# A change to a kernel

A Trainium2 kernel in raw Bass for eight cores. Each change is traced through the code before it is run; then its result is given, and at the end why.

## The inputs

From the reference program:

~~~python
kernel_name = 'mk_seq_postln_d1_jaxref_1024_7bf56a'
~~~

The reference program's inputs, by name, type and shape, before any split over the cores:

~~~text
L0_attn_h: float32 [8, 4096, 1024]
L0_attn_W_dkv: float32 [1024, 128]
L0_attn_b_dkv: float32 [128]
L0_attn_W_dq: float32 [1024, 128]
L0_attn_b_dq: float32 [128]
L0_attn_W_uk: float32 [128, 768]
L0_attn_b_uk: float32 [768]
L0_attn_W_uv: float32 [128, 1024]
L0_attn_b_uv: float32 [1024]
L0_attn_W_uq: float32 [128, 768]
L0_attn_b_uq: float32 [768]
L0_attn_W_qr: float32 [128, 256]
L0_attn_b_qr: float32 [256]
L0_attn_W_kr: float32 [1024, 256]
L0_attn_b_kr: float32 [256]
L0_attn_W_o: float32 [1024, 1024]
L0_attn_b_o: float32 [1024]
L0_ffn_kernel: float32 [1024, 1024]
L0_ffn_bias: float32 [1024]
L0_ffn_a: float32 [1024, 16]
L0_ffn_b: float32 [16, 1024]
~~~

## The kernel

This version passes the check below. Parts that the changes do not touch are left out, as marked.

~~~python
import numpy as np
import ml_dtypes
import concourse.bass as bass
import concourse.mybir as mybir
from concourse.bass_utils import run_bass_kernel_spmd
from contextlib import ExitStack
F32 = mybir.dt.float32
BF16 = mybir.dt.bfloat16
AF = mybir.ActivationFunctionType
ALU = mybir.AluOpType
AX = mybir.AxisListType
bfdt = ml_dtypes.bfloat16
D = 1024
H = 16
NP = H // 2
RANK = 16
MAGIC = 12582912.0
def _host_layout(inp, S):
    f32 = np.float32
    W_uq = np.asarray(inp["L0_attn_W_uq"], f32)
    W_uk = np.asarray(inp["L0_attn_W_uk"], f32)
    b_uq = np.asarray(inp["L0_attn_b_uq"], f32)
# ... lines 23 to 27 left out
    def cat_nope(W, b):
        Wc = np.zeros((W.shape[0], 128 * NP), f32)
        bc = np.zeros((128, NP), f32)
        for p in range(NP):
            Wc[:, 128 * p + 0:128 * p + 48] = W[:, 96 * p:96 * p + 48]
            Wc[:, 128 * p + 64:128 * p + 112] = W[:, 96 * p + 48:96 * p + 96]
            bc[0:48, p] = b[96 * p:96 * p + 48]
            bc[64:112, p] = b[96 * p + 48:96 * p + 96]
        return Wc, bc
    Wq_cat, bq_cat = cat_nope(W_uq, b_uq)
    Wk_cat, bk_cat = cat_nope(W_uk, b_uk)
    def jm(Wr, br):
        Wj = np.zeros((Wr.shape[0], 256), f32)
        bj = np.zeros((128, 2), f32)
        for h in range(16):
            for j in range(8):
                for blk in range(2):
                    Wj[:, 128 * blk + 16 * j + h] = Wr[:, 16 * h + 8 * blk + j]
                    bj[16 * j + h, blk] = br[16 * h + 8 * blk + j]
        return Wj, bj
# ... lines 48 to 78 left out
        a_l=np.asarray(inp["L0_ffn_a"], f32),
    )
SEMS = (
    "ld_small", "ld_buv", "ld_wdkv", "ld_wdq", "ld_wkr", "ld_wk", "ld_wuv", "ld_wq", "ld_tail",
    "ld_ht0", "ld_ht1", "ld_ht2", "ld_ht3", "ld_tabk", "ld_tabq", "st_cq0", "st_cq1", "st_rk",
    "ld_krot", "ld_cq", "st_rqa", "st_rqc",
    "ld_qr0", "ld_qr1", "ld_qr2", "ld_qr3", "ld_qr4", "ld_qr5", "ld_qr6", "ld_qr7",
    "ld_rec", "st_wo", "st_wf", "ld_wj0", "ld_wj1", "st_max", "ld_max",
    "ld_wo0", "ld_wo1", "ld_wo2", "ld_wo3", "ld_wf0", "ld_wf1", "ld_wf2", "ld_wf3", "ld_wfk",
    "ld_x0", "ld_x1", "st_x0", "st_x1", "st_out0", "st_out1",
    "ld_xe0", "ld_xe1", "ld_xe2", "ld_xe3", "st_end",
    "init", "bias_in", "x1b_done", "bias_e",
    "mm_ckv", "mm_cq", "mm_kr", "mm_kn", "mm_v", "s_done", "pv_done", "mm_misc",
    "mm_oe", "tr_e", "mm_ze", "mm_fe",
    "ev_ckv", "ev_cq", "ev_kr", "ev_kn", "exp_done", "ln_act", "x1b_e", "x1t_e", "fin_e", "lnr_e",
    "rope_k", "ev_v", "rope_q", "ev_misc", "den_free", "rec_done", "nrm_done", "ln_dve",
    "wj_free", "wq1", "wqz", "wscl", "add_e", "bn_e", "mv_e", "x1_e", "z_e", "nb_e",
)
def build_program(S):
    NQT = S // 512
    NKC = S // 128
    NSP = S // 512
    NPAIR = NQT * NP
    NG = NPAIR * NKC
    TU = NP * NKC
    LAST = NQT - 1
    nc = bass.Bass("TRN2", target_bir_lowering=False)
    dr = {}
    def din(name, shape, dt=F32):
        dr[name] = nc.dram_tensor(name, list(shape), dt, kind="ExternalInput").ap()
    din("h", (S, D))
# ... lines 110 to 133 left out
    out_d = nc.dram_tensor("out", [S, D], F32, kind="ExternalOutput").ap()
    def scratch(name, shape, dt):
        return nc.dram_tensor(name, list(shape), dt, kind="Internal").ap()
# ... lines 137 to 143 left out
    sbt = nc.alloc_sbuf_tensor
    Ksb = sbt("Ksb", [128, NP * S], BF16)
    Vsb = sbt("Vsb", [128, NKC * 1024], BF16)
    Qsb = sbt("Qsb", [128, NP * 512], BF16)
    Psb = sbt("Psb", [128, 4096], BF16)
    osb = sbt("osb", [128, 2 * NP * 512], BF16)
    wbuf = sbt("wbuf", [128, 8192], BF16)
    X = sbt("X", [128, 2048], F32)
    x1b = sbt("x1b", [128, 1024], BF16)
    wq_sb = sbt("wq_sb", [128, 1024], BF16)
    wqr_sb = sbt("wqr_sb", [128, 256], BF16)
    a_sb = sbt("a_sb", [128, 128], BF16)
    bpad_sb = sbt("bpad_sb", [128, 1024], BF16)
    bo_sb = sbt("bo_sb", [128, 1024], BF16)
    bf_sb = sbt("bf_sb", [128, 1024], BF16)
    ident_sb = sbt("ident_sb", [128, 128], BF16)
    ones_sb = sbt("ones_sb", [128, 32], BF16)
    cq_sb = sbt("cq_sb", [128, 512], BF16)
    cos_sb = sbt("cos_sb", [128, 512], BF16)
    sin_sb = sbt("sin_sb", [128, 512], BF16)
    qra = sbt("qra", [128, 512], BF16)
    qrs = sbt("qrs", [128, 512], BF16)
    qrc = sbt("qrc", [128, 512], BF16)
    rec = sbt("rec", [128, 256], F32)
    rbc = sbt("rbc", [128, 512], F32)
    zb_sb = sbt("zb_sb", [128, 128], BF16)
    bdkv_sb = sbt("bdkv_sb", [128, 1], F32)
    bdq_sb = sbt("bdq_sb", [128, 1], F32)
    bqc_sb = sbt("bqc_sb", [128, NP], F32)
    bkc_sb = sbt("bkc_sb", [128, NP], F32)
    bqr_sb = sbt("bqr_sb", [128, 2], F32)
    bkr_sb = sbt("bkr_sb", [128, 2], F32)
    eps_sb = sbt("eps_sb", [128, 1], F32)
    bns = sbt("bns", [128, 12], F32)
    mv = sbt("mv", [128, 2], F32)
    lnv = sbt("lnv", [128, 1], F32)
    rstd = sbt("rstd", [128, 1], F32)
    gmax = sbt("gmax", [128, 9], F32)
    scl = sbt("scl", [128, 3], F32)
    wjs = sbt("wjs", [128, 4 * 32], F32)
    assert nc.sbuf_bytes_remaining >= 0
    PS = nc.alloc_psum_tensor("PS", [128, 4096], F32)
    PSb = PS.ap().bitcast(BF16)
    def bank(b):
        return PS[:, 512 * b:512 * (b + 1)]
    def Xh(n, half):
        return X[:, 1024 * (n % 2) + 512 * half:1024 * (n % 2) + 512 * (half + 1)]
    def Xt(n):
        return X[:, 1024 * (n % 2):1024 * (n % 2 + 1)]
    def osb_pair(qt, p):
        o = 4096 * (qt % 2) + 512 * p
        return osb[:, o:o + 512]
    def osb_tok(qt, sub, c):
        o = 4096 * (qt % 2) + 512 * c + 128 * sub
        return osb[:, o:o + 128]
    def osb_sub(qt, sub):
        o = 4096 * (qt % 2)
        return osb[:, o:o + 4096].rearrange("p (c t) -> p c t", t=512)[
            :, :, 128 * sub:128 * (sub + 1)]
# ... lines 203 to 214 left out
    XE = [KsbF[:, 4096 + 1024 * i:4096 + 1024 * (i + 1)] for i in range(4)]
# ... lines 216 to 219 left out
    events = []
    def at(tile, t, st):
        events.append((tile * 256 + t, len(events), st))
    for qt in range(LAST):
        T = qt + 1
        ap_t = {}
        t = 10.0
        for sub in range(4):
# ... lines 228 to 233 left out
            at(T, e + 2, ("la", qt, 1, sub))
            at(T, e + 4, ("ap", qt, 1, sub))
            ap_t[sub] = e + 4
            at(T, e + 11.7, ("tr", qt, sub))
        t = 116.0
        for sub in range(4):
            at(T, t, ("z", qt, sub))
            t += 2.7
            for i in range(8):
                at(T, t, ("f", qt, sub, i // 4, i % 4))
                if sub == 3 and i >= 4:
                    at(T, t + 0.1, ("wo", qt, i % 4))
                t += 2.7
            e = t - 2.7
            at(T, e + 2, ("la", qt, 2, sub))
            at(T, e + 4, ("ap", qt, 2, sub))
            ap_t[4 + sub] = e + 4
        for n in range(8):
            at(T, ap_t[n - 2] + 4 if n >= 2 else 1.0 + n, ("xl", qt, 1 + n // 4, n % 4))
    for qt in range(1, NQT):
        T = qt - 1
        at(T, 99.0, ("qr", qt, 0))
        at(T, 101.0, ("qr", qt, 1))
        at(T, 103.0, ("rope", qt))
        for p in range(3):
            at(T, 106.0 + 2.5 * p, ("qp", qt, p))
        for p in range(3, 7):
            at(T, 222.0 + 4 * (p - 3) + (2 if p == 6 else 0), ("qp", qt, p))
        at(T + 1, 4.0, ("qp", qt, 7))
    for j in range(16):
        t = 16 + 7 * j if j < 8 else 96 + 10 * (j - 8)
        at(0, t, ("wj", j))
        at(0, (16 + 7 * (j - 2) if j < 10 else 96 + 10 * (j - 10)) + 2 if j >= 2 else 0.5, ("wl", j))
    at(0, 82, ("ws", 0))
    for c in range(4):
        at(0, 1.0, ("wo", -1, c))
    events.sort()
    bg_at = {}
    misc_no = {}
    n_misc = 0
    for k in range(2):
        misc_no["qr", 0, k] = n_misc
        n_misc += 1
    for p in range(NP):
        misc_no["qp", 0, p] = n_misc
        n_misc += 1
    for tm, _, st in events:
        g = int(tm) // 256 * TU + int((tm % 256) * TU / 256)
        bg_at.setdefault(min(g, NG - 1), []).append(st)
    for g in sorted(bg_at):
        for st in bg_at[g]:
            if st[0] in ("qr", "qp", "tr", "z") or (st[0] in ("o", "f") and st[4] == 3):
                misc_no[st] = n_misc
                n_misc += 1
    def misc_of(st):
        return misc_no[st[:4] + (3,)] if st[0] in ("o", "f") else misc_no[st]
    def ln_no(qt, ph, sub):
        return 8 * qt + 4 * (ph - 1) + sub
    ep_at = {}
    for P in range(NPAIR):
        for k, off in enumerate((1, 1, 1 + max(1, NKC // 5))):
            ep_at.setdefault(min((P + 1) * NKC + off, NG), []).append((P, k))
    with ExitStack() as ctx:
        sem = {n: ctx.enter_context(nc.semaphore(n)) for n in SEMS}
        block = ctx.enter_context(nc.Block())
        ld_ht = [sem["ld_ht%d" % b] for b in range(4)]
        st_cq = (sem["st_cq0"], sem["st_cq1"])
        ld_qr = [sem["ld_qr%d" % p] for p in range(8)]
        ld_wj = (sem["ld_wj0"], sem["ld_wj1"])
        ld_wo = [sem["ld_wo%d" % c] for c in range(4)]
        ld_wf = [sem["ld_wf%d" % c] for c in range(4)]
        ld_x = (sem["ld_x0"], sem["ld_x1"])
        st_x = (sem["st_x0"], sem["st_x1"])
        st_out = (sem["st_out0"], sem["st_out1"])
        ld_xe = [sem["ld_xe%d" % i] for i in range(4)]
        @block.sync
        def _(sp):
            for nm, dst in (("ident", ident_sb), ("bdkv", bdkv_sb), ("bdq", bdq_sb),
                            ("bq_cat", bqc_sb), ("bk_cat", bkc_sb),
                            ("bqr_jm", bqr_sb), ("bkr_jm", bkr_sb)):
                sp.dma_start(out=dst[:, :], in_=dr[nm]).then_inc(sem["ld_small"], 16)
            def tables_k(s):
                if s:
                    sp.wait_ge(sem["rope_k"], 5 * s)
                sp.dma_start(out=kcos, in_=dr["cosT"][:, 512 * s:512 * (s + 1)]
                             ).then_inc(sem["ld_tabk"], 16)
                sp.dma_start(out=ksin, in_=dr["sinT"][:, 512 * s:512 * (s + 1)]
                             ).then_inc(sem["ld_tabk"], 16)
            def q_step(st):
                qt, par = st[1], st[1] % 2
                tau = 512 * qt
                if st[0] == "qr" and st[2] == 0:
                    sp.wait_ge(st_cq[par], 16 * (qt // 2 + 1))
                    if qt:
                        sp.wait_ge(sem["mm_misc"], misc_no["qp", qt - 1, 7] + 1)
                        sp.wait_ge(sem["rope_q"], 5 * qt)
                    sp.dma_start(out=cq_sb[:, :], in_=cq_scr[:, tau:tau + 512]
                                 ).then_inc(sem["ld_cq"], 16)
                    sp.dma_start(out=cos_sb[:, :], in_=dr["cosT"][:, tau:tau + 512]
                                 ).then_inc(sem["ld_tabq"], 16)
                    sp.dma_start(out=sin_sb[:, :], in_=dr["sinT"][:, tau:tau + 512]
                                 ).then_inc(sem["ld_tabq"], 16)
                if st[0] == "rope":
                    sp.wait_ge(sem["ev_misc"], misc_no["qr", qt, 1] + 1)
                    sp.dma_start(out=rotq_scr[128:256, 512 * par:512 * (par + 1)],
                                 in_=qrc[:, :]).then_inc(sem["st_rqc"], 16)
                    sp.wait_ge(sem["rope_q"], 5 * qt + 5)
                    sp.dma_start(out=rotq_scr[0:128, 512 * par:512 * (par + 1)],
                                 in_=qra[:, :]).then_inc(sem["st_rqa"], 16)
                if st[0] == "qp":
                    p = st[2]
                    sp.wait_ge(sem["st_rqc"], 16 * (qt + 1))
                    sp.wait_ge(sem["st_rqa"], 16 * (qt + 1))
                    sp.wait_ge(sem["ev_misc"], misc_no[st] + 1)
                    for r0, hh in ((48, 2 * p), (112, 2 * p + 1)):
                        src = rotq_scr[:, 512 * par:512 * (par + 1)].rearrange(
                            "(b j s) c -> b j s c", b=2, j=8)[:, :, hh:hh + 1, :].rearrange(
                            "b j s c -> (b j s) c")
                        sp.dma_start(out=Qsb[r0:r0 + 16, 512 * p:512 * (p + 1)], in_=src
                                     ).then_inc(ld_qr[p], 16)
            Q0 = [("qr", 0, 0), ("qr", 0, 1), ("rope", 0)] + [("qp", 0, p) for p in range(NP)]
            tables_k(0)
            for s in range(NSP):
                tau = 512 * s
                sp.wait_ge(sem["ev_kr"], 2 * s + 2)
                sp.dma_start(out=rotk_scr[128:256, tau:tau + 512], in_=krc
                             ).then_inc(sem["st_rk"], 16)
                sp.wait_ge(sem["ev_cq"], s + 1)
                sp.dma_start(out=cq_scr[:, tau:tau + 512], in_=cqst[s % 2]
                             ).then_inc(st_cq[s % 2], 16)
                sp.wait_ge(sem["rope_k"], 5 * s + 5)
                sp.dma_start(out=rotk_scr[0:128, tau:tau + 512], in_=kra
                             ).then_inc(sem["st_rk"], 16)
                if s + 1 < NSP:
                    tables_k(s + 1)
                if s == 1:
                    q_step(Q0[0])
                sp.wait_ge(sem["st_rk"], 32 * (s + 1))
                sp.wait_ge(sem["ev_kn"], 8 * (s + 1))
                for r0, odd in ((48, 0), (112, 1)):
                    src = rotk_scr[:, tau:tau + 512].rearrange(
                        "(bj p two) c -> bj p two c", p=NP, two=2)[:, :, odd, :]
                    dst = Ksb[r0:r0 + 16, 0:NP * S].rearrange("r (p c) -> r p c", c=S)[
                        :, :, tau:tau + 512]
                    sp.dma_start(out=dst, in_=src).then_inc(sem["ld_krot"], 16)
                if s == 2:
                    for st in Q0[1:]:
                        q_step(st)
            def ep_step(P, k):
                if k == 1:
                    sp.wait_ge(sem["rec_done"], P + 1)
                    if P:
                        sp.wait_ge(sem["nrm_done"], P)
                    for hh in range(2):
                        for q in range(2):
                            for r in range(2):
                                sp.dma_start(
                                    out=rbc[64 * hh + 32 * r:64 * hh + 32 * (r + 1),
                                            256 * q:256 * (q + 1)],
                                    in_=rec[64 * hh + 32 * q:64 * hh + 32 * (q + 1), :]
                                ).then_inc(sem["ld_rec"], 16)
            def tail_step(st):
                if st[0] == "xl":
                    qt, ph, sub = st[1:]
                    n = ln_no(qt, ph, sub)
                    if n < 2:
                        sp.wait_ge(sem["wqz"], 8)
                    elif (n - 2) % 8 < 4:
                        sp.wait_ge(st_x[n % 2], 16 * (2 * ((n - 2) // 8) + (n - 2) % 4 // 2 + 1))
                        sp.wait_ge(sem["x1b_done"], 4 * ((n - 2) // 8) + (n - 2) % 4 + 1)
                    else:
                        sp.wait_ge(st_out[n % 2], 16 * (2 * ((n - 2) // 8) + (n - 2) % 4 // 2 + 1))
                    if ph == 1:
                        src = dr["h"][512 * qt + 128 * sub:512 * qt + 128 * (sub + 1), :]
                    else:
                        sp.wait_ge(st_x[sub % 2], 16 * (2 * qt + sub // 2 + 1))
                        src = x1_scr[128 * sub:128 * (sub + 1), :]
                    sp.dma_start(out=Xt(n), in_=src).then_inc(ld_x[n % 2], 16)
                if st[0] == "ap":
                    qt, ph, sub = st[1:]
                    n = ln_no(qt, ph, sub)
                    sp.wait_ge(sem["ln_dve"], 4 * n + 4)
                    if ph == 1:
                        sp.dma_start(out=x1_scr[128 * sub:128 * (sub + 1), :], in_=Xt(n)
                                     ).then_inc(st_x[n % 2], 16)
                    else:
                        sp.dma_start(out=out_d[512 * qt + 128 * sub:512 * qt + 128 * (sub + 1), :],
                                     in_=Xt(n)).then_inc(st_out[n % 2], 16)
                if st[0] == "wl":
                    j = st[1]
                    if j >= 10:
                        sp.wait_ge(sem["wqz"], j - 9)
                    elif j >= 2:
                        sp.wait_ge(sem["wj_free"], j - 1)
                    else:
                        sp.wait_ge(sem["mm_kr"], 2 * NSP)
                        sp.wait_ge(sem["mm_cq"], NSP)
                    sp.dma_start(out=Xt(j), in_=dr["W_ffn"][128 * (j % 8):128 * (j % 8 + 1), :]
                                 ).then_inc(ld_wj[j % 2], 16)
                if st[0] == "ws":
                    sp.wait_ge(sem["wscl"], 1)
                    sp.dma_start(out=max_scr[0:1, :], in_=gmax[:, 8:9]).then_inc(sem["st_max"], 16)
                    sp.wait_ge(sem["st_max"], 16)
                    sp.dma_start(out=wjs[:, :], in_=max_scr[0:1, :].partition_broadcast(128)
                                 ).then_inc(sem["ld_max"], 16)
                if st[0] == "wj" and st[1] >= 8:
                    c = st[1] - 8
                    sp.wait_ge(sem["wqz"], c + 1)
                    sp.dma_start(out=wf_p[:, 1024 * c:1024 * (c + 1)], in_=x1b[:, :]
                                 ).then_inc(sem["st_wf"], 16)
            for g in range(NG + 1):
                for P, k in ep_at.get(g, ()):
                    ep_step(P, k)
                for st in bg_at.get(g, ()):
                    if st[0] in ("qr", "qp", "rope"):
                        q_step(st)
                    else:
                        tail_step(st)
                if g == wfk_at:
                    sp.wait_ge(sem["s_done"], wfk_at)
                    for c in range(4):
                        sp.wait_ge(sem["st_wf"], 128)
                        sp.dma_start(out=wfk[:, 2048 * c:2048 * (c + 1)],
                                     in_=wf_p[:, 2048 * c:2048 * (c + 1)]
                                     ).then_inc(sem["ld_wfk"], 16)
                if g == xe_at:
                    sp.wait_ge(sem["s_done"], xe_at)
                    for i in range(4):
                        sp.dma_start(out=XE[i], in_=dr["h"][512 * LAST + 128 * i:
                                                            512 * LAST + 128 * (i + 1), :]
# ... lines 464 to 474 left out
        def _(gp):
            gp.dma_start(out=wdkv_sb, in_=dr["W_dkv"].rearrange("(c p) n -> p c n", p=128)
                         ).then_inc(sem["ld_wdkv"], 16)
            def load_h(s):
                b = s % 4
                if s >= 4:
                    gp.wait_ge(sem["mm_cq"], s - 3)
                if s >= 2:
                    gp.wait_ge(ld_ht[(s - 2) % 4], 32 * ((s - 2) // 4 + 1))
                for k in range(2):
                    gp.dma_start(
                        out=hTb[b][:, 2048 * k:2048 * (k + 1)].rearrange("p (c t) -> p c t", t=512),
                        in_=dr["hT"][512 * k:512 * (k + 1), 512 * s:512 * (s + 1)].rearrange(
                            "(c p) t -> p c t", p=128)).then_inc(ld_ht[b], 16)
# ... lines 489 to 502 left out
            gp.memset(zb_sb[:, :], 0.0).then_inc(sem["init"], 1)
            gp.memset(ones_sb[:, :], 1.0).then_inc(sem["init"], 1)
            for s in range(2, NSP):
                load_h(s)
# ... lines 507 to 511 left out
            for half in range(2):
# ... lines 513 to 515 left out
                ).then_inc(sem["st_wo"], 16)
            gp.wait_ge(sem["rope_k"], 5 * NSP)
            gp.dma_start(out=bo_sb[:, :], in_=dr["b_o"].partition_broadcast(128)
                         ).then_inc(sem["ld_tail"], 16)
            gp.dma_start(out=bf_sb[:, :], in_=dr["b_ffn"].partition_broadcast(128)
                         ).then_inc(sem["ld_tail"], 16)
            def tail_step(st):
                if st[0] == "xl":
                    qt, ph, sub = st[1:]
                    n = ln_no(qt, ph, sub)
                    if n == 0:
                        gp.wait_ge(sem["ld_tail"], 64)
                    gp.wait_ge(ld_x[n % 2], 16 * (n // 2 + 1))
                    gp.tensor_tensor(Xt(n), Xt(n), (bo_sb if ph == 1 else bf_sb)[:, :], op=ALU.add
                                     ).then_inc(sem["bias_in"], 1)
                if st[0] == "ap" and st[2] == 1:
                    qt, ph, sub = st[1:]
                    n = ln_no(qt, ph, sub)
                    gp.wait_ge(sem["ln_dve"], 4 * n + 4)
                    if n == 0:
                        gp.wait_ge(sem["st_wf"], 128)
                    elif sub:
                        gp.wait_ge(sem["mm_misc"], misc_no["tr", qt, sub - 1] + 1)
                    else:
                        gp.wait_ge(sem["mm_misc"], misc_no["tr", qt - 1, 3] + 1)
                    gp.tensor_copy(x1b[:, :], Xt(n)).then_inc(sem["x1b_done"], 1)
                if st[0] == "wo":
                    qt, c = st[1:]
                    if qt < 0:
                        gp.wait_ge(sem["st_wo"], 32)
                        gp.wait_ge(sem["mm_cq"], NSP)
                    else:
                        gp.wait_ge(sem["mm_misc"], misc_no["f", qt, 3, 1, 3] + 1)
                    gp.dma_start(out=wbuf[:, 2048 * c:2048 * (c + 1)],
                                 in_=wo_p[:, 2048 * c:2048 * (c + 1)]).then_inc(ld_wo[c], 16)
                if st[0] == "wf":
                    qt, c = st[1:]
                    gp.wait_ge(sem["st_wf"], 128)
                    gp.wait_ge(sem["mm_misc"], misc_no["o", qt, 3, 1, 3] + 1)
                    gp.dma_start(out=wbuf[:, 2048 * c:2048 * (c + 1)],
                                 in_=wf_p[:, 2048 * c:2048 * (c + 1)]).then_inc(ld_wf[c], 16)
            for g in range(NG):
                for st in bg_at.get(g, ()):
                    tail_step(st)
            gp.wait_ge(sem["pv_done"], NG)
            gp.memset(Vsb[:, 4096:4608], 0.0).then_inc(sem["init"], 1)
            for i in range(4):
                gp.wait_ge(ld_xe[i], 16)
                gp.wait_ge(sem["ld_tail"], 64)
                gp.tensor_tensor(XE[i], XE[i], bo_sb[:, :], op=ALU.add).then_inc(sem["bias_e"], 1)
            for i in range(4):
                gp.wait_ge(sem["x1_e"], i + 1)
                gp.tensor_tensor(XE[i], XE[i], bf_sb[:, :], op=ALU.add).then_inc(sem["bias_e"], 1)
        @block.tensor
        def _(pe):
            def q_step(st):
                qt = st[1]
                n = misc_no[st] if st[0] != "rope" else 0
                if st[0] == "qr":
                    blk = st[2]
                    if blk == 0:
                        pe.wait_ge(sem["ld_cq"], 16 * (qt + 1))
                        if qt == 0:
                            pe.wait_ge(sem["ld_wq"], 32)
                            pe.wait_ge(sem["ev_v"], 24)
                    if n:
                        pe.wait_ge(sem["ev_misc"], n)
                    pe.matmul(bank(7), wqr_sb[:, 128 * blk:128 * (blk + 1)], cq_sb[:, :]
                              ).then_inc(sem["mm_misc"], 1)
                if st[0] == "qp":
                    p = st[2]
                    pe.wait_ge(sem["ev_misc"], n)
                    pe.matmul(bank(7), wq_sb[:, 128 * p:128 * (p + 1)], cq_sb[:, :]
                              ).then_inc(sem["mm_misc"], 1)
            for s in range(NSP):
# ... lines 591 to 623 left out
                if s == 3:
                    pe.wait_ge(sem["ev_misc"], 10)
                for k in range(8):
                    if 8 * s + k >= 2:
# ... lines 628 to 631 left out
                    if 8 * s + k >= 2:
                        pe.wait_ge(sem["ev_v"], 8 * s + k - 1)
                    pe.matmul(bank(6 + half), ckv[:, 128 * i:128 * (i + 1)],
                              wuv_sb[:, 512 * half:512 * (half + 1)]).then_inc(sem["mm_v"], 1)
# ... lines 636 to 640 left out
            def tail_step(st):
                qt = st[1]
                if st[0] == "o":
                    sub, half, c2 = st[2:]
                    if c2 == 0:
                        pe.wait_ge(sem["ev_misc"], misc_of(st))
                    for c in (2 * c2, 2 * c2 + 1):
                        if sub == 0 and half == 0:
                            pe.wait_ge(sem["nrm_done"], NP * qt + c + 1)
                            if c % 2 == 0:
                                pe.wait_ge(ld_wo[c2], 16 * (qt + 1))
                        m = pe.matmul(bank(7), osb_tok(qt, sub, c),
                                      wbuf[:, 1024 * c + 512 * half:1024 * c + 512 * (half + 1)],
                                      start=(c == 0), stop=(c == 7))
                    if c2 == 3:
                        m.then_inc(sem["mm_misc"], 1)
                if st[0] == "tr":
                    sub = st[2]
                    pe.wait_ge(sem["ev_misc"], misc_no[st])
                    pe.wait_ge(sem["x1b_done"], 4 * qt + sub + 1)
                    for c in range(8):
                        t = pe.transpose(PSb[:, 7168 + 128 * c:7168 + 128 * (c + 1)],
                                         x1b[:, 128 * c:128 * (c + 1)], ident_sb[:, :])
                    t.then_inc(sem["mm_misc"], 1)
                if st[0] == "z":
                    sub = st[2]
                    pe.wait_ge(sem["ev_misc"], misc_no[st])
                    if qt == 0 and sub == 0:
                        pe.wait_ge(sem["ld_tail"], 64)
                    for c in range(8):
                        m = pe.matmul(PS[0:16, 3584:3712], a_sb[:, 16 * c:16 * (c + 1)],
                                      osb_tok(qt, sub, c), start=(c == 0), stop=(c == 7))
                    m.then_inc(sem["mm_misc"], 1)
                if st[0] == "f":
                    sub, half, c2 = st[2:]
                    if c2 == 0:
                        pe.wait_ge(sem["ev_misc"], misc_of(st))
                    if sub == 0 and half == 0:
                        pe.wait_ge(ld_wf[c2], 16 * (qt + 1))
                    for c in (2 * c2, 2 * c2 + 1):
                        pe.matmul(bank(7), osb_tok(qt, sub, c),
                                  wbuf[:, 1024 * c + 512 * half:1024 * c + 512 * (half + 1)],
                                  start=(c == 0), stop=False)
                    if c2 == 3:
                        pe.matmul(bank(7), zb_sb[:, :], bpad_sb[:, 512 * half:512 * (half + 1)],
                                  start=False, stop=True).then_inc(sem["mm_misc"], 1)
            def scores(g):
                qt, p, kc = g // TU, (g // NKC) % NP, g % NKC
                b0 = 1024 * (g % 2)
                if g == 0:
                    pe.wait_ge(sem["ev_ckv"], NSP)
                    pe.wait_ge(sem["ev_cq"], NSP)
                    pe.wait_ge(sem["ev_kr"], 2 * NSP)
                    pe.wait_ge(sem["ev_kn"], 8 * NSP)
                    pe.wait_ge(sem["ev_v"], 8 * NSP)
                    pe.wait_ge(sem["ld_krot"], 32 * NSP)
                if g >= 2:
                    pe.wait_ge(sem["exp_done"], g - 1)
                if kc == 0:
                    pe.wait_ge(ld_qr[p], 32 * (qt + 1))
                pe.matmul(PS[:, b0:b0 + 512], Ksb[0:64, S * p + 128 * kc:S * p + 128 * (kc + 1)],
                          Qsb[0:64, 512 * p:512 * (p + 1)], tile_position=(0, 0))
                pe.matmul(PS[:, b0 + 512:b0 + 1024],
                          Ksb[64:128, S * p + 128 * kc:S * p + 128 * (kc + 1)],
                          Qsb[64:128, 512 * p:512 * (p + 1)], tile_position=(64, 0)
                          ).then_inc(sem["s_done"], 1)
            def values(g):
                P, p, kc = g // NKC, (g // NKC) % NP, g % NKC
                first, last = kc == 0, kc == NKC - 1
                b0 = 2048 + 512 * (P % 2)
                p0 = 1024 * (g % 4)
                pe.wait_ge(sem["exp_done"], g + 1)
                if first and P >= 2:
                    pe.wait_ge(sem["nrm_done"], P - 1)
                for hh in range(2):
                    v0 = 1024 * kc + 128 * p + 64 * hh
                    pe.matmul(PS[64 * hh:64 * (hh + 1), b0:b0 + 512], Vsb[:, v0:v0 + 64],
                              Psb[:, p0 + 512 * hh:p0 + 512 * (hh + 1)], start=first, stop=last)
                if g == 0:
                    pe.wait_ge(sem["init"], 3)
                if first and P:
                    pe.wait_ge(sem["den_free"], P)
                for j in range(4):
                    m = pe.matmul(PS[32 * j:32 * (j + 1), 3072:3328], ones_sb[:, :],
                                  Psb[:, p0 + 256 * j:p0 + 256 * (j + 1)], start=first, stop=last)
                m.then_inc(sem["pv_done"], 1)
            for g in range(NG):
                scores(g)
                if g >= 2:
                    values(g - 2)
                for st in bg_at.get(g, ()):
                    if st[0] in ("qr", "qp"):
                        q_step(st)
                    else:
                        tail_step(st)
            values(NG - 2)
            values(NG - 1)
            pe.wait_ge(sem["exp_done"], NG)
            pe.wait_ge(sem["ev_misc"], n_misc)
            for i in range(4):
                for half in range(2):
                    for c in range(8):
                        if i == 0 and half == 0:
                            pe.wait_ge(sem["nrm_done"], NP * LAST + c + 1)
                            if c % 2 == 0:
                                pe.wait_ge(ld_wo[c // 2], 16 * (LAST + 1))
                        m = pe.matmul(bank(2 * i + half), osb_tok(LAST, i, c),
                                      wbuf[:, 1024 * c + 512 * half:1024 * c + 512 * (half + 1)],
                                      start=(c == 0), stop=(c == 7))
                    m.then_inc(sem["mm_oe"], 1)
            def turn(i):
                pe.wait_ge(sem["x1b_e"], i + 1)
                pe.wait_ge(sem["add_e"], 2 * i + 2)
                for c in range(8):
                    t = pe.transpose(PSb[:, 2048 * i + 128 * c:2048 * i + 128 * (c + 1)],
                                     x1be[i][:, 128 * c:128 * (c + 1)], ident_sb[:, :])
                t.then_inc(sem["tr_e"], 1)
            def lora(i):
                b0 = 1024 * i + 512
                pe.wait_ge(sem["x1t_e"], i + 1)
                for c in range(8):
                    m = pe.matmul(PS[0:16, b0:b0 + 128], a_sb[:, 16 * c:16 * (c + 1)],
                                  osb_tok(LAST, i, c), start=(c == 0), stop=(c == 7))
                m.then_inc(sem["mm_ze"], 1)
            def ffn(i):
                if i == 0:
                    pe.wait_ge(sem["ld_wfk"], 64)
                for half in range(2):
# ... lines 769 to 776 left out
                    pe.matmul(bank(2 * i + half), zbe[i], bpad_sb[:, 512 * half:512 * (half + 1)],
                              start=False, stop=True).then_inc(sem["mm_fe"], 1)
            for i in range(5):
                if i < 4:
# ... lines 781 to 785 left out
        def _(act):
# ... lines 787 to 812 left out
            def tail_step(st):
                if st[0] == "la":
                    n = ln_no(*st[1:])
                    act.wait_ge(sem["ln_dve"], 4 * n + 3)
                    act.activation(lnv[:, :], mv[:, 1:2], AF.Ln, bias=eps_sb[:, 0:1]
                                   ).then_inc(sem["ln_act"], 1)
                    act.wait_ge(sem["ln_act"], 2 * n + 1)
                    act.activation(rstd[:, :], lnv[:, :], AF.Exp, scale=-0.5
                                   ).then_inc(sem["ln_act"], 1)
            for g in range(NG):
                act.wait_ge(sem["s_done"], g + 1)
                if g >= 4:
                    act.wait_ge(sem["pv_done"], g - 3)
                if g == 0:
                    act.wait_ge(sem["init"], 3)
# ... lines 828 to 833 left out
            def inv_std(i, ph):
                c0 = 16 * ph
                n = 4 * ph + i
                act.wait_ge(sem["mv_e"], n + 1)
                act.activation(cell[i][:, c0 + 14:c0 + 15], cell[i][:, c0 + 13:c0 + 14], AF.Ln,
                               bias=eps_sb[:, 0:1]).then_inc(sem["lnr_e"], 1)
                act.wait_ge(sem["lnr_e"], 2 * n + 1)
                act.activation(cell[i][:, c0 + 15:c0 + 16], cell[i][:, c0 + 14:c0 + 15], AF.Exp,
                               scale=-0.5).then_inc(sem["lnr_e"], 1)
# ... lines 843 to 863 left out
        def _(dve):
            def rotate(a, sw, cos, sin, name, n0):
                dve.tensor_copy(sw[0:64, :], a[64:128, :]).then_inc(sem[name], 1)
                dve.tensor_copy(sw[64:128, :], a[0:64, :]).then_inc(sem[name], 1)
                dve.wait_ge(sem[name], n0 + 2)
                dve.tensor_tensor(a, a, cos, op=ALU.mult).then_inc(sem[name], 1)
                dve.tensor_tensor(sw, sw, sin, op=ALU.mult).then_inc(sem[name], 1)
                dve.wait_ge(sem[name], n0 + 4)
                dve.tensor_tensor(a, a, sw, op=ALU.add).then_inc(sem[name], 1)
            def q_step(st):
                qt = st[1]
                if st[0] == "qr":
                    blk = st[2]
                    dve.wait_ge(sem["mm_misc"], misc_no[st] + 1)
                    if qt:
                        dve.wait_ge(sem["st_rqc" if blk else "st_rqa"], 16 * qt)
                    if qt == 0 and blk == 0:
                        dve.wait_ge(sem["ld_small"], 16 * 7)
                    dve.tensor_scalar((qrc if blk else qra)[:, :], bank(7), bqr_sb[:, blk:blk + 1],
                                      None, op0=ALU.add).then_inc(sem["ev_misc"], 1)
                if st[0] == "rope":
                    dve.wait_ge(sem["ld_tabq"], 32 * (qt + 1))
                    dve.wait_ge(sem["ev_misc"], misc_no["qr", qt, 0] + 1)
                    if qt:
                        dve.wait_ge(sem["rope_q"], 5 * qt)
                    rotate(qra[:, :], qrs[:, :], cos_sb[:, :], sin_sb[:, :], "rope_q", 5 * qt)
                if st[0] == "qp":
                    p = st[2]
                    dve.wait_ge(sem["mm_misc"], misc_no[st] + 1)
                    if qt:
                        dve.wait_ge(sem["s_done"], ((qt - 1) * NP + p + 1) * NKC)
                    dve.tensor_scalar(Qsb[:, 512 * p:512 * (p + 1)], bank(7), bqc_sb[:, p:p + 1],
                                      None, op0=ALU.add).then_inc(sem["ev_misc"], 1)
            for s in range(NSP):
                dve.wait_ge(sem["ev_kr"], 2 * s + 1)
                dve.wait_ge(sem["ld_tabk"], 32 * (s + 1))
                if s:
                    dve.wait_ge(sem["rope_k"], 5 * s)
                rotate(kra, krs, kcos, ksin, "rope_k", 5 * s)
                if s == 0:
                    dve.wait_ge(sem["ld_buv"], 16)
                for k in range(8):
                    i, half = k // 2, k % 2
                    dve.wait_ge(sem["mm_v"], 8 * s + k + 1)
                    v0 = 1024 * (4 * s + i) + 512 * half
                    dve.tensor_tensor(Vsb[:, v0:v0 + 512], bank(6 + half),
                                      buv_sb[:, 512 * half:512 * (half + 1)], op=ALU.add
                                      ).then_inc(sem["ev_v"], 1)
                if s == 2:
                    q_step(("qr", 0, 0))
                    q_step(("qr", 0, 1))
                    q_step(("rope", 0))
                    for p in range(NP):
                        q_step(("qp", 0, p))
            def ep_step(P, k):
                qt, p = P // NP, P % NP
                if k == 0:
                    dve.wait_ge(sem["pv_done"], (P + 1) * NKC)
                    if P:
                        dve.wait_ge(sem["ld_rec"], 128 * P)
                    dve.tensor_copy(rec[:, :], PS[:, 3072:3328]).then_inc(sem["den_free"], 1)
                    dve.wait_ge(sem["den_free"], P + 1)
                    dve.reciprocal(rec[:, :], rec[:, :]).then_inc(sem["rec_done"], 1)
                if k == 2:
                    dve.wait_ge(sem["ld_rec"], 128 * (P + 1))
                    if qt >= 2 and p == 0:
                        dve.wait_ge(sem["mm_misc"], misc_no["f", qt - 2, 3, 1, 3] + 1)
                    dve.tensor_tensor(osb_pair(qt, p), bank(4 + P % 2), rbc[:, :], op=ALU.mult
                                      ).then_inc(sem["nrm_done"], 1)
            def stats(n, half):
                dve.wait_ge(sem["ln_dve"], 4 * n + half)
                dve.bn_stats(bns[:, 6 * half:6 * (half + 1)], Xh(n, half)).then_inc(sem["ln_dve"], 1)
                if half:
                    dve.wait_ge(sem["ln_dve"], 4 * n + 2)
                    dve.bn_aggr(mv[:, :], bns[:, :]).then_inc(sem["ln_dve"], 1)
            def tail_step(st):
                if st[0] in ("o", "f") and st[4] == 3:
                    qt, sub, half = st[1:4]
                    n = ln_no(qt, 1 if st[0] == "o" else 2, sub)
                    m = misc_of(st)
                    dve.wait_ge(sem["mm_misc"], m + 1)
                    dve.wait_ge(sem["bias_in"], n + 1)
                    dve.tensor_tensor(Xh(n, half), bank(7), Xh(n, half), op=ALU.add
                                      ).then_inc(sem["ev_misc"], 1)
                    dve.wait_ge(sem["ev_misc"], m + 1)
                    stats(n, half)
                if st[0] == "ap":
                    n = ln_no(*st[1:])
                    dve.wait_ge(sem["ln_act"], 2 * n + 2)
                    dve.tensor_scalar(Xt(n), Xt(n), mv[:, 0:1], rstd[:, 0:1], op0=ALU.subtract,
                                      op1=ALU.mult).then_inc(sem["ln_dve"], 1)
                if st[0] == "tr":
                    qt, sub = st[1:]
                    dve.wait_ge(sem["mm_misc"], misc_no[st] + 1)
                    dve.tensor_copy(osb_sub(qt, sub),
                                    PSb[:, 7168:8192].rearrange("p (c t) -> p c t", t=128)
                                    ).then_inc(sem["ev_misc"], 1)
                if st[0] == "z":
                    qt, sub = st[1:]
                    dve.wait_ge(sem["mm_misc"], misc_no[st] + 1)
                    if qt == 0 and sub == 0:
                        dve.wait_ge(sem["init"], 3)
                    dve.tensor_copy(zb_sb[0:16, :], PS[0:16, 3584:3712]).then_inc(sem["ev_misc"], 1)
                if st[0] == "wj":
                    j = st[1]
                    dve.wait_ge(ld_wj[j % 2], 16 * (j // 2 + 1))
                    if j < 8:
                        dve.tensor_reduce(gmax[:, j:j + 1], Xt(j), axis=AX.X, op=ALU.max,
                                          apply_absolute_value=True).then_inc(sem["wj_free"], 1)
                    if j == 7:
                        dve.wait_ge(sem["wj_free"], 8)
                        dve.tensor_reduce(gmax[:, 8:9], gmax[:, 0:8], axis=AX.X, op=ALU.max
                                          ).then_inc(sem["wscl"], 1)
                    if j >= 8:
                        dve.wait_ge(sem["wscl"], 4)
                        dve.tensor_scalar(Xt(j), Xt(j), scl[:, 2:3], MAGIC, op0=ALU.mult,
                                          op1=ALU.add).then_inc(sem["wq1"], 1)
                        dve.wait_ge(sem["wq1"], j - 7)
                        if j == 8:
                            dve.wait_ge(st_cq[0], 16 * ((NSP + 1) // 2))
                            dve.wait_ge(st_cq[1], 16 * (NSP // 2))
                        else:
                            dve.wait_ge(sem["st_wf"], 16 * (j - 8))
                        dve.tensor_scalar(x1b[:, :], Xt(j), MAGIC, scl[:, 1:2], op0=ALU.subtract,
                                          op1=ALU.mult).then_inc(sem["wqz"], 1)
                if st[0] == "ws":
                    dve.wait_ge(sem["ld_max"], 16)
                    dve.tensor_reduce(scl[:, 0:1], wjs[:, :], axis=AX.X, op=ALU.max
                                      ).then_inc(sem["wscl"], 1)
                    dve.wait_ge(sem["wscl"], 2)
                    dve.tensor_scalar(scl[:, 1:2], scl[:, 0:1], float(np.float32(1.0 / 7.0)), None,
                                      op0=ALU.mult).then_inc(sem["wscl"], 1)
                    dve.wait_ge(sem["wscl"], 3)
                    dve.reciprocal(scl[:, 2:3], scl[:, 1:2]).then_inc(sem["wscl"], 1)
            for g in range(NG + 1):
                for P, k in ep_at.get(g, ()):
# ... lines 1000 to 1006 left out
            def add_stats(i, ph):
                c0 = 16 * ph
                for half in range(2):
                    n = 8 * ph + 2 * i + half
                    hs = slice(512 * half, 512 * (half + 1))
                    dve.wait_ge(sem["mm_fe" if ph else "mm_oe"], 2 * i + half + 1)
                    dve.wait_ge(sem["bias_e"], 4 * ph + i + 1)
                    dve.tensor_tensor(XE[i][:, hs], bank(2 * i + half), XE[i][:, hs], op=ALU.add
# ... lines 1015 to 1022 left out
            def neg_mean(i, ph):
                c0 = 16 * ph
                n = 4 * ph + i
                dve.wait_ge(sem["lnr_e"], 2 * n + 2)
                dve.wait_ge(sem["mv_e"], n + 1)
                dve.tensor_scalar(cell[i][:, c0 + 14:c0 + 15], cell[i][:, c0 + 12:c0 + 13],
                                  cell[i][:, c0 + 15:c0 + 16], -1.0, op0=ALU.mult, op1=ALU.mult
                                  ).then_inc(sem["nb_e"], 1)
            def norm1(i):
                dve.wait_ge(sem["x1b_e"], i + 1)
                dve.tensor_scalar(XE[i], XE[i], cell[i][:, 12:13], cell[i][:, 15:16],
                                  op0=ALU.subtract, op1=ALU.mult).then_inc(sem["x1_e"], 1)
            def z_copy(i):
                dve.wait_ge(sem["mm_ze"], i + 1)
                if i == 0:
                    dve.wait_ge(sem["init"], 4)
                dve.tensor_copy(zbe[i][0:16, :], PS[0:16, 1024 * i + 512:1024 * i + 640]
                                ).then_inc(sem["z_e"], 1)
# ... lines 1041 to 1060 left out
def kernel(**inputs):
    h_all = np.asarray(inputs["L0_attn_h"], np.float32)
    B, S, _ = h_all.shape
# ... lines 1064 to 1076 left out
~~~

## The check

Each version is built for the chip and then run in the instruction-level simulator with its race detector on. The run must end, and the outputs must be finite and agree with the reference within bounds. A version can fail by a data race, a semaphore race, a deadlock, NaN or inf, wrong values, a read of memory that it has not written, or a refusal by the build. The simulator fills memory that was never written with NaN and refuses most reads of bytes that still belong to an earlier tile.

## Change 1, to the kernel above

~~~diff
--- before.py
+++ after.py
@@ -91,7 +91,7 @@
     "mm_ckv", "mm_cq", "mm_kr", "mm_kn", "mm_v", "s_done", "pv_done", "mm_misc",
     "mm_oe", "tr_e", "mm_ze", "mm_fe",
     "ev_ckv", "ev_cq", "ev_kr", "ev_kn", "exp_done", "ln_act", "x1b_e", "x1t_e", "fin_e", "lnr_e",
-    "rope_k", "ev_v", "rope_q", "ev_misc", "den_free", "rec_done", "nrm_done", "ln_dve",
+    "rope_k", "ev_v", "rope_q", "ev_misc", "pv_free", "rec_done", "nrm_done", "ln_dve",
     "wj_free", "wq1", "wqz", "wscl", "add_e", "bn_e", "mv_e", "x1_e", "z_e", "nb_e",
 )
 def build_program(S):
@@ -166,6 +166,7 @@
     qrc = sbt("qrc", [128, 512], BF16)
     rec = sbt("rec", [128, 256], F32)
     rbc = sbt("rbc", [128, 512], F32)
+    xs = sbt("xs", [128, 512], F32)
     zb_sb = sbt("zb_sb", [128, 128], BF16)
     bdkv_sb = sbt("bdkv_sb", [128, 1], F32)
     bdq_sb = sbt("bdq_sb", [128, 1], F32)
@@ -252,6 +253,7 @@
             at(T, ap_t[n - 2] + 4 if n >= 2 else 1.0 + n, ("xl", qt, 1 + n // 4, n % 4))
     for qt in range(1, NQT):
         T = qt - 1
+        at(T, 70.0, ("ql", qt))
         at(T, 99.0, ("qr", qt, 0))
         at(T, 101.0, ("qr", qt, 1))
         at(T, 103.0, ("rope", qt))
@@ -289,9 +291,12 @@
         return misc_no[st[:4] + (3,)] if st[0] in ("o", "f") else misc_no[st]
     def ln_no(qt, ph, sub):
         return 8 * qt + 4 * (ph - 1) + sub
+    values_at = {g: [] for g in range(NG + 1)}
+    for u in range(NG):
+        values_at[min(u + (3 if u % NKC == 0 and u else 2), NG)].append(u)
     ep_at = {}
     for P in range(NPAIR):
-        for k, off in enumerate((1, 1, 1 + max(1, NKC // 5))):
+        for k, off in enumerate((1, 2, 3, 3, 3 + max(1, NKC // 5))):
             ep_at.setdefault(min((P + 1) * NKC + off, NG), []).append((P, k))
     with ExitStack() as ctx:
         sem = {n: ctx.enter_context(nc.semaphore(n)) for n in SEMS}
@@ -322,7 +327,7 @@
             def q_step(st):
                 qt, par = st[1], st[1] % 2
                 tau = 512 * qt
-                if st[0] == "qr" and st[2] == 0:
+                if st[0] == "ql":
                     sp.wait_ge(st_cq[par], 16 * (qt // 2 + 1))
                     if qt:
                         sp.wait_ge(sem["mm_misc"], misc_no["qp", qt - 1, 7] + 1)
@@ -351,7 +356,7 @@
                             "b j s c -> (b j s) c")
                         sp.dma_start(out=Qsb[r0:r0 + 16, 512 * p:512 * (p + 1)], in_=src
                                      ).then_inc(ld_qr[p], 16)
-            Q0 = [("qr", 0, 0), ("qr", 0, 1), ("rope", 0)] + [("qp", 0, p) for p in range(NP)]
+            Q0 = [("ql", 0), ("rope", 0)] + [("qp", 0, p) for p in range(NP)]
             tables_k(0)
             for s in range(NSP):
                 tau = 512 * s
@@ -380,8 +385,8 @@
                     for st in Q0[1:]:
                         q_step(st)
             def ep_step(P, k):
-                if k == 1:
-                    sp.wait_ge(sem["rec_done"], P + 1)
+                if k == 3:
+                    sp.wait_ge(sem["rec_done"], 2 * (P + 1))
                     if P:
                         sp.wait_ge(sem["nrm_done"], P)
                     for hh in range(2):
@@ -445,7 +450,7 @@
                 for P, k in ep_at.get(g, ()):
                     ep_step(P, k)
                 for st in bg_at.get(g, ()):
-                    if st[0] in ("qr", "qp", "rope"):
+                    if st[0] in ("ql", "qp", "rope"):
                         q_step(st)
                     else:
                         tail_step(st)
@@ -698,43 +703,52 @@
                     pe.wait_ge(sem["exp_done"], g - 1)
                 if kc == 0:
                     pe.wait_ge(ld_qr[p], 32 * (qt + 1))
-                pe.matmul(PS[:, b0:b0 + 512], Ksb[0:64, S * p + 128 * kc:S * p + 128 * (kc + 1)],
-                          Qsb[0:64, 512 * p:512 * (p + 1)], tile_position=(0, 0))
-                pe.matmul(PS[:, b0 + 512:b0 + 1024],
-                          Ksb[64:128, S * p + 128 * kc:S * p + 128 * (kc + 1)],
-                          Qsb[64:128, 512 * p:512 * (p + 1)], tile_position=(64, 0)
-                          ).then_inc(sem["s_done"], 1)
+                for hh in range(2):
+                    rows = slice(64 * hh, 64 * (hh + 1))
+                    for j in range(4):
+                        k0 = S * p + 128 * kc + 32 * j
+                        m = pe.matmul(PS[32 * j:32 * (j + 1), b0 + 512 * hh:b0 + 512 * (hh + 1)],
+                                      Ksb[rows, k0:k0 + 32], Qsb[rows, 512 * p:512 * (p + 1)],
+                                      tile_position=(64 * hh, 32 * j))
+                m.then_inc(sem["s_done"], 1)
             def values(g):
                 P, p, kc = g // NKC, (g // NKC) % NP, g % NKC
                 first, last = kc == 0, kc == NKC - 1
-                b0 = 2048 + 512 * (P % 2)
                 p0 = 1024 * (g % 4)
                 pe.wait_ge(sem["exp_done"], g + 1)
-                if first and P >= 2:
-                    pe.wait_ge(sem["nrm_done"], P - 1)
-                for hh in range(2):
-                    v0 = 1024 * kc + 128 * p + 64 * hh
-                    pe.matmul(PS[64 * hh:64 * (hh + 1), b0:b0 + 512], Vsb[:, v0:v0 + 64],
-                              Psb[:, p0 + 512 * hh:p0 + 512 * (hh + 1)], start=first, stop=last)
-                if g == 0:
+                for r in range(2):
+                    rows = slice(64 * r, 64 * (r + 1))
+                    b0 = 2048 + 512 * r
+                    if first and P:
+                        pe.wait_ge(sem["pv_free"], 3 * P - 2 + r)
+                    for j in range(4):
+                        v0 = 1024 * kc + 128 * p + 32 * j
+                        pe.matmul(PS[32 * j:32 * (j + 1), b0:b0 + 512], Vsb[rows, v0:v0 + 32],
+                                  Psb[rows, p0 + 512 * (j // 2):p0 + 512 * (j // 2 + 1)],
+                                  start=first, stop=last, tile_position=(64 * r, 32 * j))
+                if kc % 2 == 0:
+                    return
+                if g == 1:
                     pe.wait_ge(sem["init"], 3)
-                if first and P:
-                    pe.wait_ge(sem["den_free"], P)
-                for j in range(4):
-                    m = pe.matmul(PS[32 * j:32 * (j + 1), 3072:3328], ones_sb[:, :],
-                                  Psb[:, p0 + 256 * j:p0 + 256 * (j + 1)], start=first, stop=last)
-                m.then_inc(sem["pv_done"], 1)
+                if kc == 1 and P:
+                    pe.wait_ge(sem["pv_free"], 3 * P)
+                for u in (g - 1, g):
+                    for j in range(4):
+                        p0 = 1024 * (u % 4) + 256 * j
+                        m = pe.matmul(PS[32 * j:32 * (j + 1), 3072:3328], ones_sb[:, :],
+                                      Psb[:, p0:p0 + 256], start=u % NKC == 0, stop=u % NKC == NKC - 1)
+                m.then_inc(sem["pv_done"], 2)
             for g in range(NG):
                 scores(g)
-                if g >= 2:
-                    values(g - 2)
+                for u in values_at[g]:
+                    values(u)
                 for st in bg_at.get(g, ()):
                     if st[0] in ("qr", "qp"):
                         q_step(st)
                     else:
                         tail_step(st)
-            values(NG - 2)
-            values(NG - 1)
+            for u in values_at[NG]:
+                values(u)
             pe.wait_ge(sem["exp_done"], NG)
             pe.wait_ge(sem["ev_misc"], n_misc)
             for i in range(4):
@@ -920,15 +934,24 @@
                 if k == 0:
                     dve.wait_ge(sem["pv_done"], (P + 1) * NKC)
                     if P:
+                        dve.wait_ge(sem["nrm_done"], P)
+                    dve.tensor_copy(xs[:, :], bank(4)).then_inc(sem["pv_free"], 1)
+                    dve.wait_ge(sem["pv_free"], 3 * P + 1)
+                    dve.tensor_tensor(xs[:, :], bank(5), xs[:, :], op=ALU.add
+                                      ).then_inc(sem["pv_free"], 1)
+                    if P:
                         dve.wait_ge(sem["ld_rec"], 128 * P)
-                    dve.tensor_copy(rec[:, :], PS[:, 3072:3328]).then_inc(sem["den_free"], 1)
-                    dve.wait_ge(sem["den_free"], P + 1)
-                    dve.reciprocal(rec[:, :], rec[:, :]).then_inc(sem["rec_done"], 1)
-                if k == 2:
+                    dve.tensor_copy(rec[:, :], PS[:, 3072:3328]).then_inc(sem["pv_free"], 1)
+                if k in (1, 2):
+                    if k == 1:
+                        dve.wait_ge(sem["pv_free"], 3 * P + 3)
+                    cols = slice(128 * (k - 1), 128 * k)
+                    dve.reciprocal(rec[:, cols], rec[:, cols]).then_inc(sem["rec_done"], 1)
+                if k == 4:
                     dve.wait_ge(sem["ld_rec"], 128 * (P + 1))
                     if qt >= 2 and p == 0:
                         dve.wait_ge(sem["mm_misc"], misc_no["f", qt - 2, 3, 1, 3] + 1)
-                    dve.tensor_tensor(osb_pair(qt, p), bank(4 + P % 2), rbc[:, :], op=ALU.mult
+                    dve.tensor_tensor(osb_pair(qt, p), xs[:, :], rbc[:, :], op=ALU.mult
                                       ).then_inc(sem["nrm_done"], 1)
             def stats(n, half):
                 dve.wait_ge(sem["ln_dve"], 4 * n + half)
~~~

### Trace

**Step 1. The hunks in order.**
- SEMS: `den_free` becomes `pv_free`.
- New SBUF tensor `xs`, [128, 512] F32.
- New event `("ql", qt)` at (qt-1, 70).
- `values_at` is added. `ep_at` now has offsets 1, 2, 3, 3, 3+max(1, NKC//5) for k = 0..4.
- SP: the loads of `cq_sb`, `cos_sb` and `sin_sb` move from "qr" to "ql". `Q0` is reshaped. The `rbc` spread moves to k==3 and waits for `rec_done` 2(P+1).
- PE `scores`: eight 64x32-tile matmuls into the two score banks.
- PE `values`: row tile r goes to bank 4+r, and the ones matmuls run in pairs into bank 6, with `pv_done` += 2.
- PE main loop and tail go by `values_at`.
- DVE: the epilogue adds banks 4 and 5 into `xs`, splits the reciprocal, and normalises from `xs`.

**Step 2. Space for `xs`.** Prologue actions at s == 2 and s == 3 require S of at least 2048. The tight case is S = 4096. In bytes: Ksb and Vsb 131072; Qsb and Psb 16384, to 147456; osb and wbuf 32768, to 180224; X and x1b 10240, to 190464; wq, wqr, a 2816, to 193280; bpad, bo, bf 6144, to 199424; ident and ones 320, to 199744; cq, cos, sin, qra, qrs, qrc 6144, to 205888; rec, rbc, zb 3328, to 209216; the small tensors with wjs 716, to 209932. `xs` brings 211980. The Trainium skill's SBUF page gives about 208 KiB usable, about 212,800 bytes. That leaves about 800 bytes, and rounding each small tensor to 32 bytes costs under 300. It fits on the printed allocations.

**Step 3. The "ql" event.** Does every engine ignore it where it should? It is not in the `misc_no` list. PE and gp pass it to `tail_step`, which has no such branch. SP catches it with `if st[0] in ("ql", "qp", "rope")`, and "qr" on SP now does nothing. In the prologue `Q0[0]` is `("ql", 0)` at s == 1, and `Q0[1:]` starts at rope, whose wait for `misc_no["qr", 0, 1] + 1` remains. For qt = 1, the reload of `cq_sb` waits for mm_misc of `("qp", 0, 7)`, the last reader, and for rope_q 5, the last reader of the tables. For qt = 2, qp(1, 7) is at tile 1, t = 4, ahead of t = 70 in the same tile. Neither a race nor a cycle appears.

**Step 4. Scores.** For g = 0, hh = 0 writes bank 0 in four column quadrants from row tile 0, and hh = 1 writes bank 1 from row tile 64. For g = 1 the banks are 2 and 3. Do two row tiles ever share a bank at once? `b0 + 512 * hh` separates them. Key 32j+i lands at partition 32j+i from `k0 = S * p + 128 * kc + 32 * j`, as before. The row position matches the operand start 64*hh and the column position matches the output start 32*j. Only the last of eight matmuls increments. The skill's TensorE page says MATMULs complete in program order, so `s_done` covers all eight.

**Step 5. Values arithmetic.** j = 0, 1 take V columns 128p..128p+63 with P columns 0:512; j = 2, 3 take the second head and columns 512:1024. Rows r = 0, 1 are the two key halves, summed later. That equals the old product. `start=first` clears only the bank and quadrant being written, so the four j groups are independent. The row tiles go to banks 4 and 5, so the different-row-tile collision is avoided. All 128 partitions and 512 columns of both banks are written.

**Step 6. Pairing and Psb reuse.** Take NKC = 32. u = 0 runs at g = 2 and returns early; u = 1 runs at g = 3, waits for init 3, runs ones for u = 0 and 1, and sets pv_done to 2. exp(4) waits for pv_done 1, met only at 2, after both slots are read. exp(5) waits for 2. exp(6) waits for 3, met at 4.

At a boundary, u = 32 and 33 both run at g = 35, in list order. exp(35) waits for 32, set by values(31) at g = 33. scores(35) waits for exp_done 34, that is exp(33), which needs pv_done 30. exp(36) waits for 33, met at 34 by values(33). scores(36) needs exp_done 35, free of any values past 31. No cycle results. At the end u = NG-2 and NG-1 both run at `values_at[NG]`, and pv_done totals NG. values(NG-1) waits for exp_done NG; exp(NG-1) waits for pv_done NG-4, set by values(NG-5) in the loop. It closes.

**Step 7. PSUM release.** Could PE overwrite bank 4 while DVE reads it? For P = 1, r = 0 waits for pv_free 1 (`xs` copy of bank 4), r = 1 for 2 (the add reading bank 5), and the first ones matmul for `3 * P` = 3 (the read of bank 6). For P = 2 the counts are 4, 5 and 6. Each matches DVE's sequence of three increments per P. While DVE reads bank 5, PE may write bank 4, a different bank. All increments come from one in-order engine.

**Step 8. The DVE epilogue.** The copy into `xs` waits for `nrm_done` P, so the previous multiply has read it. The add waits for `3 * P + 1` and has only one PSUM input. The `rec` copy waits for ld_rec 128P, so the DMAs have read it. k = 1 waits for `3 * P + 3`, which covers both the rec copy and the xs add. k = 2 touches other columns and follows that wait. k = 4 reads `xs` after the same wait, and `rbc` after ld_rec 128(P+1). SP at k = 3 needs both reciprocals: 2(P+1). Eight DMAs give 128. `rbc` reuse is held by nrm_done P. The two SBUF inputs of the final multiply both start at partition 0.

**Step 9. Deadlock across engines.** PE at G+3 (G = P*NKC) needs DVE k = 0 at G+1 for P-1. That needs pv_done G, from PE at G+1, and nrm_done P-1, whose k = 4 lies at G-NKC+9 and needs SP's k = 3 at G-NKC+3. Background events ahead of it belong to g at most G, and their mm_misc partners on PE are there too. Normalisation moves from offset 7 to 9. The first "o" at t = 10 waits for nrm_done on PE only, while DVE k = 4 needs no later PE trip. With NKC = 16, k = 4 is at offset 6 and "o" near 5, yet PE's wait still needs nothing of PE beyond offset 2. For the last P all k clamp to NG in order 0..4, and SP's k = 3 is answered by DVE's k = 1, 2 before its k = 4 wait.

**Step 10. The tail.** Banks 4 and 5 are rewritten by `bank(2 * i + half)` for i = 2, after PE has waited for nrm_done of all eight pairs, hence after the `xs` reads. Bank 6 is likewise read before. Vsb's memset waits for pv_done NG, which is reached.

**Step 11. Unseen lines.** DVE's main loop body (1000 to 1006), ACT's exp body, the overlays at 203 to 214, and the partly left out functions cannot be checked. A leftover `den_free` there would fail, but nothing printed shows one.

**Step 12. Weighing.** No printed line gives a fault. The riskiest new access is row tile 0's restart on bank 4 against the copy into `xs`, closed by `pe.wait_ge(sem["pv_free"], 3 * P - 2 + r)`. Second is Psb reuse under paired increments, closed by the exp wait for g-3. The remaining doubt is the builder's view of 64x32 tiles and about 1 KiB of space. The forecast is a pass.

Verdict before the run: it passes the check (chance of passing: 82 in 100).

### Result

The version passed the check. It also gave the right result on a Trainium2 chip.

## Why change 1 passed

A near version failed with a data race:

~~~text
PsumBankConflict: PSUM bank conflict (core 0): PE WRITE(PS) and the earlier PE WRITE(PS) both use PSUM bank 6, partitions 0-31, and nothing orders them: the earlier instruction is PE instruction #423 and engine PE is only synchronized with PE instructions through #402. PSUM collision: two Tensor Engine matmuls from different row tiles (stationary operands at SBUF partitions 64 and 0, tiling mode 64x32) write the same PSUM bank quadrant (partitions 0-31 and 0-31) without ordering. The PE array runs different row tiles of one tiling mode concurrently; on trn2 this is NRT error 1004 (PSUM_COLLISION) at 4 or more fp32 columns per matmul and silently wrong sums at 1-2 columns.
[cut]
~~~

From that version to this one (the hunks that bear on the fault; one other is left out):

~~~diff
--- before.py
+++ after.py
@@ -717,32 +717,26 @@
                 p0 = 1024 * (g % 4)
                 pe.wait_ge(sem["exp_done"], g + 1)
-                def value(lo):
-                    rows = slice(0, 64) if lo else slice(64, 128)
-                    b0 = 2048 if lo else 2560
+                for r in range(2):
+                    rows = slice(64 * r, 64 * (r + 1))
+                    b0 = 2048 + 512 * r
+                    if first and P:
+                        pe.wait_ge(sem["pv_free"], 3 * P - 2 + r)
                     for j in range(4):
                         v0 = 1024 * kc + 128 * p + 32 * j
                         pe.matmul(PS[32 * j:32 * (j + 1), b0:b0 + 512], Vsb[rows, v0:v0 + 32],
                                   Psb[rows, p0 + 512 * (j // 2):p0 + 512 * (j // 2 + 1)],
-                                  start=first, stop=last, tile_position=(rows.start, 32 * j))
-                def total(lo):
-                    rows = slice(0, 64) if lo else slice(64, 128)
+                                  start=first, stop=last, tile_position=(64 * r, 32 * j))
+                if kc % 2 == 0:
+                    return
+                if g == 1:
+                    pe.wait_ge(sem["init"], 3)
+                if kc == 1 and P:
+                    pe.wait_ge(sem["pv_free"], 3 * P)
+                for u in (g - 1, g):
                     for j in range(4):
-                        m = pe.matmul(PS[32 * j:32 * (j + 1), 3072:3328], ones_sb[rows, :],
-                                      Psb[rows, p0 + 256 * j:p0 + 256 * (j + 1)],
-                                      start=first and not lo, stop=last and lo,
-                                      tile_position=(rows.start, 32 * j))
-                    return m
-                if first and P:
-                    pe.wait_ge(sem["pv_free"], 3 * P - 2)
-                value(True)
-                if g == 0:
-                    pe.wait_ge(sem["init"], 3)
-                if first and P:
-                    pe.wait_ge(sem["pv_free"], 3 * P - 1)
-                total(False)
-                if first and P:
-                    pe.wait_ge(sem["pv_free"], 3 * P)
-                value(False)
-                total(True).then_inc(sem["pv_done"], 1)
+                        p0 = 1024 * (u % 4) + 256 * j
+                        m = pe.matmul(PS[32 * j:32 * (j + 1), 3072:3328], ones_sb[:, :],
+                                      Psb[:, p0:p0 + 256], start=u % NKC == 0, stop=u % NKC == NKC - 1)
+                m.then_inc(sem["pv_done"], 2)
             for g in range(NG):
                 scores(g)
~~~

The change splits `scores` and `values` into 64x32 tiles, so row tiles 0 and 64 can run at once in the PE array. The rule, from the message and the Trainium skill's PSUM page, is that different row tiles must not write one bank quadrant at the same time. The page adds that software must ensure this. MATMULs completing in program order does not lift it.

The passing version keeps the row tiles in separate banks. In `scores` it is `b0 + 512 * hh`. In `values`, `b0 = 2048 + 512 * r` gives row tile 0 bank 4 and row tile 64 bank 5, and DVE sums them through `xs`. The denominator in bank 6 is never split by rows: `ones_sb[:, :]` against `Psb[:, p0:p0 + 256]` contracts all 128 partitions, so every write there has the same row position.

The near version did split it. `total(False)` used partitions 64 to 127, `total(True)` used 0 to 63, and both wrote `PS[32 * j:32 * (j + 1), 3072:3328]`, which is bank 6. Nothing between them within one `g` waited for the first to finish: there was `value(False)` and, at the first chunk of a later pair, a wait for `pv_free` at `3 * P`, a count that DVE raises for the pair before. The message names bank 6, partitions 0-31, stationary operands at 64 and 0, mode 64x32. Only the totals write bank 6 in that mode, and partitions 0-31 are their j = 0, so the pair is j = 0 of a `total(False)` and of a `total(True)`. Whether both calls belong to one `g` or to neighbouring ones is not printed.

The trace in hindsight. The forecast was right. Steps 4 and 5 decided it: `b0 + 512 * hh` and bank 4+r keep the row tiles apart. Bank 6 was left thinner. Step 1 names "the ones matmuls run in pairs into bank 6" and step 6 counts them, but no step says that they span all 128 rows, which is what the near version lacked. Step 12 ranked the bank 4 restart as riskiest instead.

The recount agrees: 211980 bytes with about 800 left, `pv_free` 1, 2, 3 and then 4, 5, 6, and values 32 and 33 at trip 35. The pass settles the doubts about 64x32 tiles and space at the build. Step 9's event order on DVE and step 11 rest on left-out lines.

To carry over. When a contraction is split over PE row tiles, list the bank and quadrant of every matmul of each row tile, small side sums included, and where different row tiles of one tiling mode would write one bank quadrant, require separate banks or quadrants, or a wait or an explicit drain between them.
